# A change to a kernel

A Trainium2 kernel in raw Bass for eight cores. Each change is traced through the code before it is run; then its result is given, and at the end why.

## The inputs

From the reference program:

~~~python
kernel_name = 'mk_seq_preln_d1_jaxref_2048_1afed4'
def setup_inputs(seed: int = 0):
    np.random.seed(seed)
    _w = jnp.asarray
    def _L0_attn_setup():
        import jax, jax.numpy as jnp
        import numpy as np
        HEADS = 16
        key = jax.random.key(seed)
        ks = jax.random.split(key, 5)
        B, T, D = (2, 2048, 2048)
        s = 0.02
        return {'x': jax.random.normal(ks[0], (B, T, D), dtype=jnp.float32), 'Wq': jax.random.normal(ks[1], (D, D), dtype=jnp.float32) * s, 'Wk': jax.random.normal(ks[2], (D, D), dtype=jnp.float32) * s, 'Wv': jax.random.normal(ks[3], (D, D), dtype=jnp.float32) * s, 'Wo': jax.random.normal(ks[4], (D, D), dtype=jnp.float32) * s}
    _L0_attn_in = _L0_attn_setup()
    def _L0_ffn_setup():
        import jax, jax.numpy as jnp
        import numpy as np
        NORM_EPS = 1e-05
        def _quant_input(x):
            s = 127.0 / jnp.clip(jnp.max(jnp.abs(x), axis=-1, keepdims=True), 1e-05, None)
            return jnp.clip(jnp.round(x * s), -128.0, 127.0) / s
        def _rmsnorm(x, w, eps):
            return x * jax.lax.rsqrt(jnp.mean(x * x, axis=-1, keepdims=True) + eps) * w
        key = jax.random.key(seed)
        k0, k1, k2 = jax.random.split(key, 3)
        dim, hidden = (2048, 5632)
        x = jax.random.normal(k0, (4, 2048, dim), dtype=jnp.float32)
        w13 = jax.random.normal(k1, (2 * hidden, dim), dtype=jnp.float32) * 0.02
        w2 = jax.random.normal(k2, (dim, hidden), dtype=jnp.float32) * 0.02
        norm_w = jnp.ones((hidden,), dtype=jnp.float32)
        return {'x': x, 'w13': w13, 'w2': w2, 'norm_w': norm_w}
    _L0_ffn_in = _L0_ffn_setup()
    _d = {
        "L0_attn_x": _L0_attn_in["x"],
        "L0_attn_Wq": _L0_attn_in["Wq"],
        "L0_attn_Wk": _L0_attn_in["Wk"],
        "L0_attn_Wv": _L0_attn_in["Wv"],
        "L0_attn_Wo": _L0_attn_in["Wo"],
        "L0_ffn_w13": _L0_ffn_in["w13"],
        "L0_ffn_w2": _L0_ffn_in["w2"],
        "L0_ffn_norm_w": _L0_ffn_in["norm_w"],
    }
    _x0 = _d["L0_attn_x"]
    _d["L0_attn_x"] = jax.random.normal(jax.random.fold_in(jax.random.key(seed), 1), (4, 2048, 2048), dtype=_x0.dtype)
    del _x0
    return _d
~~~

## The kernel

This version passes the check below. Parts that the changes do not touch are left out, as marked.

~~~python
import contextlib
import numpy as np
import concourse.bass as bass
import concourse.mybir as mybir
from concourse.alu_op_type import AluOpType
from concourse.bass_utils import run_bass_kernel_spmd
F32 = mybir.dt.float32
BF16 = mybir.dt.bfloat16
AF = mybir.ActivationFunctionType
AX = mybir.AxisListType
ADD = AluOpType.add
SUB = AluOpType.subtract
MUL = AluOpType.mult
MAXOP = AluOpType.max
EPS = 1e-5
MAGIC = 12582912.0
RSCALE = 1.0 / 32.0
T, D, H, F = 2048, 2048, 16, 5632
TQ = T // 2
NB = T // 128
NQB = TQ // 128
DC = D // 128
FB = F // 128
NP = FB // 11
ISC = 1.0 / float(np.sqrt(T))
KIB = 1024
BASE = 16512
STEPS = []
for _i in range(NQB):
    if _i < 4:
        STEPS.append((_i, _i * 128, 512))
    STEPS.append((_i, max(512, _i * 128), TQ))
NS = len(STEPS)
FIRST = [k for k in range(NS) if STEPS[k][1] == STEPS[k][0] * 128]
PRE = []
for _b in range(NB):
    PRE.append([("V", 0, _b)])
    if _b % 4 == 3:
        PRE[_b].append(("K", 0, _b // 4))
        if _b // 4 < 2:
            PRE[_b].append(("Q", 0, _b // 4))
PRE[NB - 1].append(("S", 0, 0))
MAIN = []
for _h in range(H):
    m = []
    if _h < H - 1:
        m += [("K", _h + 1, 0), ("K", _h + 1, 2), ("Q", _h + 1, 0),
              ("Q", _h + 1, 1), ("K", _h + 1, 1), ("K", _h + 1, 3)]
        g = _h // 4
        if g < 3 and _h % 4 < 3:
            lo, hi = ((0, 6), (6, 11), (11, 16))[_h % 4]
            m += [("V", g + 1, b) for b in range(lo, hi)]
            if _h % 4 == 2:
                m.append(("S", g + 1, 0))
    else:
        m += [("O", 0, 0), ("O", 1, 0)]
    MAIN.append(m)
UNITS = {"V": 16, "K": 16, "Q": 16, "S": 14, "O": 15}
TILES = [x for seg in PRE for x in seg] + [x for m in MAIN for x in m]
INDEX = {x: n for n, x in enumerate(TILES)}
def last_index(kind, a):
    return max(n for x, n in INDEX.items() if x[0] == kind and x[1] == a)
def fill_counts(h):
    total = sum(UNITS[x[0]] for x in MAIN[h])
    return [(k + 1) * total // NS - k * total // NS for k in range(NS)]
def tiles_done(h, k):
    upto = sum(fill_counts(h)[:k + 1])
    before = upto - fill_counts(h)[k]
    out, at = [], 0
    for x in MAIN[h]:
        at += UNITS[x[0]]
        if before < at <= upto:
            out.append(x)
    return out
FT = [(0, 0), (1, 0), (0, 1), (1, 1)]
# ... lines 76 to 78 left out
NT = len(FT)
LAST_OF_HALF = [max(t for t in range(NT) if FT[t][1] == hf) for hf in range(2)]
LAST_OF_FB = [max(t for t in range(NT) if FT[t][0] == fb) for fb in range(FB)]
def build_program():
    nc = bass.Bass("TRN2", target_bir_lowering=False)
    xt_d = nc.dram_tensor("xt", [T, D], F32, kind="ExternalInput").ap()
    wqk_d = nc.dram_tensor("wqk", [H, 128, 2 * D], F32, kind="ExternalInput").ap()
    wv_d = nc.dram_tensor("wv", [4, 128, DC * 512], F32, kind="ExternalInput").ap()
    wo_d = nc.dram_tensor("wo", [4, 128, DC * 512], F32, kind="ExternalInput").ap()
    w13_d = nc.dram_tensor("w13", [FB, 128, 2 * D], F32, kind="ExternalInput").ap()
    w2_d = nc.dram_tensor("w2", [4, 128, FB * 512], F32, kind="ExternalInput").ap()
    nw_d = nc.dram_tensor("nw", [128, FB], F32, kind="ExternalInput").ap()
    id_d = nc.dram_tensor("ident", [128, 128], F32, kind="ExternalInput").ap()
    mask_d = nc.dram_tensor("masks", [128, 256], F32, kind="ExternalInput").ap()
    out_d = nc.dram_tensor("out", [TQ, D], F32, kind="ExternalOutput").ap()
    x1sp_d = nc.dram_tensor("x1sp", [TQ, D], F32, kind="ExternalOutput").ap()
    def place(name, offset, cols, dtype):
        return nc.alloc_sbuf_tensor_at(name, [128, cols], dtype, offset=BASE + offset)
    identb = place("identb", 0, 128, BF16)
    identf = place("identf", 256, 128, F32)
    masks = place("masks_sb", 768, 256, F32)
    onesb = place("onesb", 1792, 128, BF16)
    onesf = place("onesf", 2048, 128, F32)
    ind = place("ind", 2560, 64, BF16)
    cnt = place("cnt", 2688, 8, F32)
    epsc = place("epsc", 2720, 1, F32)
    nw = place("nw_sb", 2752, FB, F32)
    nw2 = place("nw2", 3904, FB, F32)
    bst = [place(f"bst{i}", 2944 + 96 * i, 24, F32) for i in range(2)]
    vsuf = [place(f"vsuf{i}", 3136 + 128 * i, 32, F32) for i in range(2)]
    cols = place("cols", 3392, 128, F32)
# ... lines 110 to 130 left out
    wv = place("wv_sb", 116 * KIB, DC * 512, BF16)
# ... lines 132 to 137 left out
    eb = [place(f"eb{i}", (188 + 2 * i) * KIB, 1024, BF16) for i in range(3)]
    xin = [place(f"xin{i}", (68 + 8 * i) * KIB, D, F32) for i in range(3)]
    xhat = [place(f"xhat{i}", (92 + 4 * i) * KIB, D, BF16) for i in range(2)]
    wo = [place("wo0", 100 * KIB, DC * 512, BF16), place("wo1", 116 * KIB, DC * 512, BF16),
          place("wo2", 36 * KIB, DC * 512, BF16), place("wo3", 52 * KIB, DC * 512, BF16)]
    xqfm = place("xqfm", 4 * KIB, DC * TQ, BF16)
    x1s = [place(f"x1s{i}", (148 + 8 * i) * KIB, D, F32) for i in range(3)]
    yb = place("yb", 132 * KIB, D, F32)
    xq = [place(f"xq{i}", (140 + 4 * i) * KIB, D, BF16) for i in range(2)]
    xres = [place(f"xres{i}", (202 + 2 * i) * KIB, 512, F32) for i in range(2)]
    arena = place("arena", 36 * KIB, FB * TQ, BF16)
    mxacc = place("mxacc", 124 * KIB, TQ, F32)
    sqacc = place("sqacc", 128 * KIB, TQ, F32)
    slab = [place(f"slab{i}", o * KIB, 2 * D, BF16) for i, o in enumerate((194, 186, 132, 140))]
    rt = [place(f"rt{i}", (172 + 2 * i) * KIB, 512, F32) for i in range(2)]
    ut = [place(f"ut{i}", (176 + 2 * i) * KIB, 512, F32) for i in range(2)]
# ... lines 154 to 163 left out
    PS = es.enter_context(nc.psum_tensor("PS", [128, 4096], F32))
    PSb = PS[:].bitcast(BF16)
    sem = lambda name: es.enter_context(nc.semaphore(name))
    def bank(b, w=512):
        return PS[:, b * 512: b * 512 + w]
    d_const = sem("d_const")
    d_constb = sem("d_constb")
    d_x = [sem(f"d_x{i}") for i in range(3)]
    d_wv = sem("d_wv")
    d_wqk = [sem(f"d_wqk{i}") for i in range(2)]
    d_wo = [sem(f"d_wo{i}") for i in range(4)]
    d_xres = [sem(f"d_xres{i}") for i in range(2)]
    d_sp = [sem(f"d_sp{i}") for i in range(3)]
    d_w13 = [sem(f"d_w13{i}") for i in range(4)]
    d_w2 = [sem(f"d_w2{i}") for i in range(NW2)]
    d_x1r = [sem(f"d_x1r{i}") for i in range(4)]
    d_out = [sem(f"d_out{i}") for i in range(4)]
    g_const = sem("g_const")
    g_acc = sem("g_acc")
    a_sd = sem("a_sd")
    a_xh = sem("a_xh")
    a_pj = sem("a_pj")
    a_exp = sem("a_exp")
    a_sd2 = sem("a_sd2")
    a_y = sem("a_y")
    a_z = sem("a_z")
    a_r = sem("a_r")
    a_sq = sem("a_sq")
    a_sd4 = sem("a_sd4")
    v_stat = sem("v_stat")
    v_rs = sem("v_rs")
    v_ev = sem("v_ev")
    v_mask = sem("v_mask")
    v_pvu = sem("v_pvu")
    v_att = sem("v_att")
    v_wo = sem("v_wo")
    v_st2 = sem("v_st2")
    v_rs2 = sem("v_rs2")
# ... lines 202 to 212 left out
    p_t = sem("p_t")
    p_pj = sem("p_pj")
    p_s = sem("p_s")
    p_pv = sem("p_pv")
    p_wo = sem("p_wo")
# ... lines 218 to 222 left out
    p_w2 = sem("p_w2")
    ST1_AT, BC1_AT = 5, 11
    PASSES = [(e, hf) for e in range(4) for hf in range(2)]
    blk = es.enter_context(nc.Block())
    @blk.sync
    def sync_program(sy):
        sy.dma_start(xin[0][:], xt_d[0:128, :]).then_inc(d_x[0], 16)
        sy.dma_start(identf[:], id_d[:]).then_inc(d_const, 16)
        sy.dma_start(masks[:], mask_d[:]).then_inc(d_const, 16)
        sy.dma_start(nw[:], nw_d[:]).then_inc(d_const, 16)
        for b in range(1, NB):
            if b >= 3:
                sy.wait_ge(a_xh, b - 2)
            sy.dma_start(xin[b % 3][:], xt_d[b * 128:(b + 1) * 128, :]).then_inc(d_x[b % 3], 16)
        for n in range(NQB * 4):
            tc, e = divmod(n, 4)
            if n >= 2:
                sy.wait_ge(v_wo, n - 1)
            sy.dma_start(xres[n % 2][:], xt_d[tc * 128:(tc + 1) * 128, e * 512:(e + 1) * 512]
                         ).then_inc(d_xres[n % 2], 16)
            if e == 1 and tc >= 1:
                sy.wait_ge(v_wo, 4 * tc)
                sy.dma_start(x1sp_d[(tc - 1) * 128:tc * 128, :], x1s[(tc - 1) % 3][:]
                             ).then_inc(d_sp[(tc - 1) % 3], 16)
        sy.wait_ge(v_wo, 4 * NQB)
        sy.dma_start(x1sp_d[(NQB - 1) * 128:NQB * 128, :], x1s[(NQB - 1) % 3][:]
                     ).then_inc(d_sp[(NQB - 1) % 3], 16)
        for i in range(3):
            sy.wait_ge(d_sp[i], 16 * len(range(i, NQB, 3)))
        sy.wait_ge(p_f, 2 * NT)
        idx = 0
        for p, (e, hf) in enumerate(PASSES):
            for j in range(4):
                tc = hf * 4 + j
                if idx >= 4:
                    sy.wait_ge(v_o, idx - 3)
                sy.dma_start(x1r[idx % 4][:], x1sp_d[tc * 128:(tc + 1) * 128, e * 512:(e + 1) * 512]
                             ).then_inc(d_x1r[idx % 4], 16)
                if idx >= 3:
                    o = idx - 3
                    oe, ohf = PASSES[o // 4]
                    otc = ohf * 4 + o % 4
                    sy.wait_ge(v_o, o + 1)
                    sy.dma_start(out_d[otc * 128:(otc + 1) * 128, oe * 512:(oe + 1) * 512],
                                 ot[o % 4][:]).then_inc(d_out[o % 4], 16)
                idx += 1
        for o in range(idx - 3, idx):
            oe, ohf = PASSES[o // 4]
            otc = ohf * 4 + o % 4
            sy.wait_ge(v_o, o + 1)
            sy.dma_start(out_d[otc * 128:(otc + 1) * 128, oe * 512:(oe + 1) * 512],
                         ot[o % 4][:]).then_inc(d_out[o % 4], 16)
        for i in range(4):
            sy.wait_ge(d_out[i], 16 * (idx // 4))
    @blk.gpsimd
    def gpsimd_program(g):
        g.dma_start(identb[:], id_d[:]).then_inc(d_constb, 16)
        g.dma_start(wv[:], wv_d[0]).then_inc(d_wv, 16)
        g.dma_start(wqk[0][:], wqk_d[0]).then_inc(d_wqk[0], 16)
        g.dma_start(wqk[1][:], wqk_d[1]).then_inc(d_wqk[1], 16)
        g.memset(onesb[:], 1.0)
        g.memset(onesf[:], 1.0)
        g.memset(epsc[:], EPS)
        g.memset(ind[:], 0.0)
        g.drain()
        for i in range(1, NQB):
            g.memset(ind[:, i * 8:i * 8 + i], 1.0)
        for j in range(NQB):
            g.memset(cnt[:, j:j + 1], 128.0 * (NB - 2 - 2 * j))
        g.drain()
        g.memset(cols[:, 126:128], 0.0).then_inc(g_const, 1)
        g.wait_ge(p_pj, last_index("V", 0) + 1)
        g.dma_start(wv[:], wv_d[1]).then_inc(d_wv, 16)
        for h in range(2, H):
            g.wait_ge(p_pj, max(last_index("K", h - 2), last_index("Q", h - 2)) + 1)
            g.dma_start(wqk[h % 2][:], wqk_d[h]).then_inc(d_wqk[h % 2], 16)
            if h in (4, 8):
                g.wait_ge(p_pj, last_index("V", h // 4) + 1)
                g.dma_start(wv[:], wv_d[h // 4 + 1]).then_inc(d_wv, 16)
            if h == 12:
                g.wait_ge(p_pj, last_index("V", 3) + 1)
                g.dma_start(wo[1][:], wo_d[1]).then_inc(d_wo[1], 16)
            if h == 13:
                g.wait_ge(p_pv, 12 * NS)
                g.dma_start(wo[0][:], wo_d[0]).then_inc(d_wo[0], 16)
        g.wait_ge(p_pj, max(last_index("K", H - 1), last_index("Q", H - 1)) + 1)
        g.dma_start(wo[2][:], wo_d[2]).then_inc(d_wo[2], 16)
        g.dma_start(wo[3][:], wo_d[3]).then_inc(d_wo[3], 16)
        g.wait_ge(p_pv, H * NS)
        g.dma_start(slab[0][:], w13_d[0]).then_inc(d_w13[0], 16)
        g.wait_ge(v_att, 2 * H)
        g.dma_start(slab[1][:], w13_d[1]).then_inc(d_w13[1], 16)
        g.wait_ge(p_t2, 2 * NQB)
        g.dma_start(slab[2][:], w13_d[2]).then_inc(d_w13[2], 16)
        g.dma_start(slab[3][:], w13_d[3]).then_inc(d_w13[3], 16)
        for t, (fb, hf) in enumerate(FT):
# ... lines 319 to 322 left out
            else:
                g.wait_ge(g_acc, t)
                g.tensor_tensor(acc, acc, sq[t % 2][:], op=ADD).then_inc(g_acc, 1)
            for nxt in range(4, FB):
                if LAST_OF_FB[nxt - 4] == t:
                    g.wait_ge(p_f, 2 * t + 2)
                    g.dma_start(slab[nxt % 4][:], w13_d[nxt]).then_inc(d_w13[nxt % 4], 16)
            if t in (40, 44):
                pc = (t - 40) // 4
                g.wait_ge(v_xq, 2 * NQB)
                for i in range(3):
                    g.wait_ge(d_sp[i], 16 * len(range(i, NQB, 3)))
                g.dma_start(w2s[pc][:], w2_d[0][:, pc * 5632:(pc + 1) * 5632]).then_inc(d_w2[pc], 16)
        for pc in range(2, 4 * NP):
# ... lines 337 to 349 left out
    def tensor_program(t):
        def project(n):
            kind, a, b = TILES[n]
            pb = n % 2
            if n >= 2:
                t.wait_ge(a_pj, n - 1)
            if kind == "V":
                t.wait_ge(d_wv, 16 * (a + 1))
                if a == 0:
                    t.wait_ge(v_ev, 2 * b + 2)
                for c in range(DC):
                    ins = t.matmul(bank(pb), lnx[:, c * T + b * 128:c * T + b * 128 + 128],
                                   wv[:, c * 512:c * 512 + 512], start=(c == 0), stop=(c == DC - 1))
                    if c == DC - 1:
                        ins.then_inc(p_pj, 1)
                    yield
            elif kind in ("K", "Q"):
                t.wait_ge(d_wqk[a % 2], 16 * (a // 2 + 1))
                if a == 0:
                    t.wait_ge(v_ev, 8 * b + 8)
                w0 = D if kind == "K" else 0
                for c in range(DC):
                    ins = t.matmul(bank(pb), wqk[a % 2][:, w0 + c * 128:w0 + c * 128 + 128],
                                   lnx[:, c * T + b * 512:c * T + b * 512 + 512],
                                   start=(c == 0), stop=(c == DC - 1))
                    if c == DC - 1:
                        ins.then_inc(p_pj, 1)
                    yield
            elif kind == "S":
                t.wait_ge(a_pj, n)
                k = 0
                for hh in range(4):
                    for i in range(1, NQB):
                        for blkno in (i, NQB + i):
                            ins = t.matmul(PS[:, pb * 512 + hh * 8:pb * 512 + hh * 8 + 8],
                                           vt[a % 2][:, blkno * 512 + hh * 128:blkno * 512 + hh * 128 + 128],
                                           ind[:, i * 8:i * 8 + 8],
                                           start=(k == 0), stop=(k == 55), skip_group_check=True)
                            k += 1
                            if k == 56:
                                ins.then_inc(p_pj, 1)
                            if k % 4 == 0:
                                yield
            else:
                t.wait_ge(d_wo[a], 16)
                t.wait_ge(v_att, 2 * (H - 2) + 1)
                for c in range(DC - 1):
                    t.matmul(bank(pb), att[:, c * TQ:c * TQ + 128],
                             wo[a][:, c * 512:c * 512 + 512], start=(c == 0), stop=False)
                    yield
        def transposes1(b):
            t.wait_ge(a_xh, b + 1)
            if b >= 2:
                t.wait_ge(v_ev, 2 * b - 2)
            for half in range(2):
                bo = (4 + 2 * (b % 2) + half) * 1024
                for i in range(8):
                    c = half * 8 + i
                    ins = t.transpose(PSb[:, bo + i * 128:bo + i * 128 + 128],
                                      xhat[b % 2][:, c * 128:c * 128 + 128], identb[:])
                ins.then_inc(p_t, 1)
        t.wait_ge(d_constb, 16)
        t.wait_ge(g_const, 1)
        transposes1(0)
        n = 0
        for b in range(NB):
            if b + 1 < NB:
                transposes1(b + 1)
            for _ in PRE[b]:
                for _u in project(n):
                    pass
                n += 1
        def fill_stream(first):
            for m in range(first, len(TILES)):
                yield from project(m)
        stream = fill_stream(n)
        for h in range(H):
            hh, vb = h % 4, vt[(h // 4) % 2]
            for k, (i, lo, hi) in enumerate(STEPS):
                K = h * NS + k
                w = hi - lo
                half = lo // 512
                if k == 0:
                    t.wait_ge(a_pj, max(last_index("K", h), last_index("Q", h)) + 1)
                    if h % 4 == 0:
                        t.wait_ge(a_pj, INDEX[("S", h // 4, 0)] + 1)
                t.wait_ge(a_exp, K)
                t.matmul(bank(2, w), kf[h % 2][:, i * 128:i * 128 + 128],
                         qf[h % 2][:, lo:hi], start=True, stop=True)
                t.matmul(bank(3, w), kf[h % 2][:, TQ + i * 128:TQ + i * 128 + 128],
                         qf[h % 2][:, lo:hi], start=True, stop=True).then_inc(p_s, 1)
                for _ in range(fill_counts(h)[k]):
                    next(stream)
                t.wait_ge(a_exp, K + 1)
                if i == 0 and h >= 1:
                    t.wait_ge(v_pvu, 2 * h - 1 + half)
                o0 = lo - half * 512
                last = (i == (3 if half == 0 else 7))
                e = eb[K % 3]
                for x in range(2):
# ... lines 450 to 457 left out
        def transposes2(tc):
            t.wait_ge(v_xqr, tc + 1)
            if tc >= 2:
                t.wait_ge(v_xq, 2 * tc - 2)
            else:
                t.wait_ge(v_pvu, 2 * H)
            for half in range(2):
                bo = (4 + 2 * (tc % 2) + half) * 1024
                for i in range(8):
                    c = half * 8 + i
                    ins = t.transpose(PSb[:, bo + i * 128:bo + i * 128 + 128],
                                      xq[tc % 2][:, c * 128:c * 128 + 128], identb[:])
                ins.then_inc(p_t2, 1)
        for tc in range(NQB):
            for e in range(4):
                n = tc * 4 + e
                t.wait_ge(d_wo[e], 16)
                if n in (2, 3):
                    t.wait_ge(a_exp, H * NS)
                if n >= 4:
                    t.wait_ge(v_wo, n - 3)
                for c in range(DC - 1 if n < 2 else 0, DC):
                    if c == DC - 1:
                        t.wait_ge(v_att, 2 * H - 1 if tc < 4 else 2 * H)
                    elif c == 0:
                        t.wait_ge(v_att, 2 * H - 3 if tc < 4 else 2 * H - 2)
                    ins = t.matmul(bank(n % 4), att[:, c * TQ + tc * 128:c * TQ + tc * 128 + 128],
                                   wo[e][:, c * 512:c * 512 + 512], start=(c == 0), stop=(c == DC - 1))
                ins.then_inc(p_wo, 1)
            if tc >= 1:
                transposes2(tc - 1)
        def stats_transposes(hf, b0):
            t.wait_ge(v_mx, LAST_OF_HALF[hf] + 1)
            for j in range(4):
                t.transpose(PS[:, b0 * 512 + j * 128:b0 * 512 + j * 128 + 128],
                            mxacc[:, hf * 512 + j * 128:hf * 512 + j * 128 + 128], identf[:])
            t.wait_ge(g_acc, LAST_OF_HALF[hf] + 1)
            for j in range(4):
                ins = t.transpose(PS[:, (b0 + 1) * 512 + j * 128:(b0 + 1) * 512 + j * 128 + 128],
                                  sqacc[:, hf * 512 + j * 128:hf * 512 + j * 128 + 128], identf[:])
            ins.then_inc(p_st, 1)
        def broadcast(hf, b0):
            t.wait_ge(v_dg, hf + 1)
            t.matmul(bank(b0), onesf[:], dg[:], start=True, stop=True).then_inc(p_bc, 1)
        t.wait_ge(d_const, 48)
        for ti, (fb, hf) in enumerate(FT):
            b0 = 2 * (ti % 4)
            t.wait_ge(d_w13[fb % 4], 16 * (fb // 4 + 1))
            t.wait_ge(v_xq, NQB if hf == 0 else 2 * NQB)
            if ti < 2:
                t.wait_ge(v_wo, 4 * NQB)
            elif ti < 4:
                t.wait_ge(v_xq, 2 * NQB)
            else:
                t.wait_ge(a_r, ti - 3)
                t.wait_ge(v_u, ti - 3)
            if ti == NT - 1:
                t.wait_ge(v_bc, 1)
            for x in range(2):
                for c in range(DC):
                    ins = t.matmul(bank(b0 + x), slab[fb % 4][:, x * D + c * 128:x * D + c * 128 + 128],
                                   xqfm[:, c * TQ + hf * 512:c * TQ + hf * 512 + 512],
                                   start=(c == 0), stop=(c == DC - 1))
                ins.then_inc(p_f, 1)
            if ti == 0:
                transposes2(NQB - 1)
            if ti == NT - 3:
                stats_transposes(0, 6)
            if ti == NT - 2:
                broadcast(0, 6)
        for p, (e, hf) in enumerate(PASSES):
            if p == 0:
# ... lines 530 to 535 left out
            order = ([(f, j) for f in range(FB) for j in range(4)] if p < len(PASSES) - 1
                     else [(f, j) for j in range(4) for f in range(FB)])
            for f, j in order:
                pc = e * NP + f // 11
# ... lines 540 to 561 left out
    def scalar_program(s):
        def evacuate(x):
            kind, a, b = x
            n = INDEX[x]
            pb = n % 2
            s.wait_ge(p_pj, n + 1)
            if kind == "V":
                s.activation(vt[a % 2][:, b * 512:b * 512 + 512], bank(pb), AF.Copy).then_inc(a_pj, 1)
            elif kind == "K":
                s.activation(kf[a % 2][:, b * 512:b * 512 + 512], bank(pb), AF.Copy).then_inc(a_pj, 1)
            elif kind == "Q":
                s.activation(qf[a % 2][:, b * 512:b * 512 + 512], bank(pb), AF.Copy).then_inc(a_pj, 1)
            else:
                if a >= 2:
                    s.wait_ge(v_pvu, 8 * (a - 1))
                s.activation(vsuf[a % 2][:], bank(pb, 32), AF.Copy).then_inc(a_pj, 1)
        s.wait_ge(g_const, 1)
        for b in range(NB + 2):
            if b < NB:
                s.wait_ge(v_stat, b + 1)
                s.activation(sd[b % 2], mv[b % 2][:, 1:2], AF.Sqrt, bias=epsc[:]).then_inc(a_sd, 1)
                s.wait_ge(v_rs, b + 1)
                if b >= 2:
                    s.wait_ge(p_t, 2 * b - 2)
                s.activation(xhat[b % 2][:], xin[b % 3][:], AF.Identity, bias=nmr[b % 2],
                             scale=rstd[b % 2]).then_inc(a_xh, 1)
            if b >= 2:
                for x in PRE[b - 2]:
                    evacuate(x)
        for h in range(H):
            for k, (i, lo, hi) in enumerate(STEPS):
                K = h * NS + k
                w = hi - lo
                s.wait_ge(p_s, K + 1)
                if k in FIRST:
                    s.wait_ge(v_mask, h * NQB + i + 1)
                if K >= 3:
                    s.wait_ge(p_pv, K - 2)
# ... lines 600 to 605 left out
        for tc in range(NQB):
            s.wait_ge(v_st2, tc + 1)
            s.activation(sd[tc % 2], mv[tc % 2][:, 1:2], AF.Sqrt, bias=epsc[:]).then_inc(a_sd2, 1)
            s.wait_ge(v_rs2, tc + 1)
            if tc >= 1:
                s.wait_ge(v_xqr, tc)
            s.activation(yb[:], x1s[tc % 3][:], AF.Identity, bias=nmr[tc % 2],
                         scale=rstd[tc % 2]).then_inc(a_y, 1)
            s.wait_ge(v_s1, tc + 1)
            s.activation(yb[:], yb[:], AF.Copy, scale=s1[tc % 2]).then_inc(a_z, 1)
        def square(ti):
            fb, hf = FT[ti]
            s.wait_ge(v_g, ti + 1)
            if ti >= 2:
                s.wait_ge(g_acc, ti - 1)
                s.wait_ge(v_mx, ti - 1)
            s.activation(sq[ti % 2][:], arena[:, fb * TQ + hf * 512:fb * TQ + hf * 512 + 512],
                         AF.Square).then_inc(a_sq, 1)
        for ti in range(NT):
            s.wait_ge(p_f, 2 * ti + 1)
            if ti >= 2:
                s.wait_ge(v_g, ti - 1)
            s.activation(rt[ti % 2][:], bank(2 * (ti % 4)), AF.Relu, scale=RSCALE).then_inc(a_r, 1)
            if ti >= 1:
                square(ti - 1)
            if ti == NT - 2:
                s.wait_ge(v_ms, 1)
                s.activation(mt4, mx4, AF.Sqrt)
                s.activation(sd4, ms4, AF.Sqrt, bias=epsc[:]).then_inc(a_sd4, 1)
        square(NT - 1)
        s.wait_ge(v_ms, 2)
        s.activation(mt4, mx4, AF.Sqrt)
        s.activation(sd4, ms4, AF.Sqrt, bias=epsc[:]).then_inc(a_sd4, 1)
    @blk.vector
    def vector_program(v):
        lnx3 = lnx[:].rearrange("p (c w) -> p c w", w=T)
        v.wait_ge(g_const, 1)
        v.wait_ge(d_const, 48)
        v.tensor_tensor(nw2[:], nw[:], nw[:], op=MUL)
        def evac_t1(b):
            for half in range(2):
                v.wait_ge(p_t, 2 * b + half + 1)
                bo = (4 + 2 * (b % 2) + half) * 1024
                v.tensor_copy(lnx3[:, half * 8:half * 8 + 8, b * 128:b * 128 + 128],
                              PSb[:, bo:bo + 1024].rearrange("p (c w) -> p c w", w=128)).then_inc(v_ev, 1)
        def moments(x, i, landed):
            for e in range(4):
                landed(e)
                v.bn_stats(bst[i][:, 6 * e:6 * e + 6], x[:, e * 512:e * 512 + 512])
            v.drain()
            return v.bn_aggr(mv[i], bst[i][:])
        def shift_scale(i):
            v.reciprocal(rstd[i], sd[i])
            v.drain()
            return v.scalar_tensor_tensor(nmr[i], mv[i][:, 0:1], -1.0, rstd[i], op0=MUL, op1=MUL)
        for b in range(NB):
            v.wait_ge(d_x[b % 3], 16 * (b // 3 + 1))
            if b >= 2:
                v.wait_ge(a_xh, b - 1)
            moments(xin[b % 3], b % 2, lambda e: None).then_inc(v_stat, 1)
            if b >= 1:
                evac_t1(b - 1)
            v.wait_ge(a_sd, b + 1)
            shift_scale(b % 2).then_inc(v_rs, 1)
        evac_t1(NB - 1)
        def head_sums(h, half):
            g = h // 4
            last = 6 if half == 0 else NS - 1
            v.wait_ge(p_pv, h * NS + last + 1)
            if h % 4 == 0:
                v.wait_ge(a_pj, INDEX[("S", g, 0)] + 1)
            suf = vsuf[g % 2][:, (h % 4) * 8 + half * 4:(h % 4) * 8 + half * 4 + 4]
            v.tensor_tensor(pvu[half][:].rearrange("p (j w) -> p j w", w=128),
                            bank(4 + half).rearrange("p (j w) -> p j w", w=128),
                            suf.unsqueeze(2).to_broadcast([128, 4, 128]), op=ADD)
            v.tensor_tensor(zs[half][:].rearrange("p (j w) -> p j w", w=128),
                            bank(6 + half).rearrange("p (j w) -> p j w", w=128),
                            cnt[:, half * 4:half * 4 + 4].unsqueeze(2).to_broadcast([128, 4, 128]),
                            op=ADD).then_inc(v_pvu, 1)
        def head_recip(half, piece):
            if piece == 0:
                v.drain()
            v.reciprocal(rz[half][:, piece * 256:piece * 256 + 256],
                         zs[half][:, piece * 256:piece * 256 + 256])
        def head_out(h, half):
            v.drain()
            v.tensor_tensor(att[:, h * TQ + half * 512:h * TQ + half * 512 + 512],
                            pvu[half][:], rz[half][:], op=MUL).then_inc(v_att, 1)
        mask3 = masks[:].rearrange("p (x w) -> p x w", x=2)
        for h in range(H):
            for k, (i, lo, hi) in enumerate(STEPS):
                if k not in FIRST:
                    continue
                v.wait_ge(p_s, h * NS + k + 1)
                s3 = PS[:, 1024:2048].rearrange("p (x w) -> p x w", x=2)[:, :, 0:128]
                v.tensor_tensor(s3, s3, mask3, op=MUL).then_inc(v_mask, 1)
                if i == 0 and h >= 1:
                    head_sums(h - 1, 1)
# ... lines 704 to 717 left out
        def evac_t2(tc):
            xq3 = xqfm[:].rearrange("p (c w) -> p c w", w=TQ)
            for half in range(2):
                v.wait_ge(p_t2, 2 * tc + half + 1)
                bo = (4 + 2 * (tc % 2) + half) * 1024
                v.tensor_copy(xq3[:, half * 8:half * 8 + 8, tc * 128:tc * 128 + 128],
                              PSb[:, bo:bo + 1024].rearrange("p (c w) -> p c w", w=128)).then_inc(v_xq, 1)
        def row_scale(tc):
            v.wait_ge(a_y, tc + 1)
            v.reduce_max(mx1, yb[:], axis=AX.X, apply_absolute_value=True)
            v.drain()
            v.tensor_scalar(rs1[:, tc:tc + 1], mx1, EPS, 1.0 / 127.0, op0=MAXOP, op1=MUL)
            v.drain()
            v.reciprocal(s1[tc % 2], rs1[:, tc:tc + 1]).then_inc(v_s1, 1)
        def round_row(tc):
            v.wait_ge(a_z, tc + 1)
            if tc >= 2:
                v.wait_ge(p_t2, 2 * tc - 2)
            v.tensor_scalar(xq[tc % 2][:], yb[:], MAGIC, MAGIC, op0=ADD, op1=SUB).then_inc(v_xqr, 1)
        for tc in range(NQB):
            x1 = x1s[tc % 3]
            for e in range(4):
                n = tc * 4 + e
                v.wait_ge(p_wo, n + 1)
                v.wait_ge(d_xres[n % 2], 16 * (n // 2 + 1))
                if e == 0 and tc >= 3:
                    v.wait_ge(a_y, tc - 2)
                    v.wait_ge(d_sp[tc % 3], 16 * (tc // 3))
                v.tensor_tensor(x1[:, e * 512:e * 512 + 512], bank(n % 4), xres[n % 2][:],
                                op=ADD).then_inc(v_wo, 1)
                if tc >= 1 and e == 0:
                    row_scale(tc - 1)
                if tc >= 1 and e == 1:
                    round_row(tc - 1)
                v.wait_ge(v_wo, n + 1)
                v.bn_stats(bst[tc % 2][:, 6 * e:6 * e + 6], x1[:, e * 512:e * 512 + 512])
            v.drain()
            v.bn_aggr(mv[tc % 2], bst[tc % 2][:]).then_inc(v_st2, 1)
            v.wait_ge(a_sd2, tc + 1)
            shift_scale(tc % 2).then_inc(v_rs2, 1)
            if tc >= 1:
                evac_t2(tc - 1)
        row_scale(NQB - 1)
        round_row(NQB - 1)
        v.drain()
        v.tensor_tensor(t3, rs1, rs1, op=MUL)
        v.drain()
        v.scalar_tensor_tensor(t3, t3, 1.0 / (RSCALE * RSCALE), rs1, op0=MUL, op1=MUL)
        def gate(ti):
            fb, hf = FT[ti]
            g0 = arena[:, fb * TQ + hf * 512:fb * TQ + hf * 512 + 512]
            v.wait_ge(a_r, ti + 1)
            v.wait_ge(p_f, 2 * ti + 2)
            v.tensor_tensor(ut[ti % 2][:], bank(2 * (ti % 4) + 1), rt[ti % 2][:], op=MUL).then_inc(v_u, 1)
            if ti >= 1:
                peak(ti - 1)
            v.wait_ge(v_u, ti + 1)
            v.tensor_tensor(g0, ut[ti % 2][:], rt[ti % 2][:], op=MUL).then_inc(v_g, 1)
        def peak(ti):
            fb, hf = FT[ti]
            acc = mxacc[:, hf * 512:hf * 512 + 512]
            v.wait_ge(a_sq, ti + 1)
            if fb == 0:
                v.tensor_scalar(acc, sq[ti % 2][:], nw2[:, 0:1], None, op0=MUL).then_inc(v_mx, 1)
            else:
                v.wait_ge(v_mx, ti)
                v.scalar_tensor_tensor(acc, sq[ti % 2][:], nw2[:, fb:fb + 1], acc,
                                       op0=MUL, op1=MAXOP).then_inc(v_mx, 1)
        def scales(hf, b0):
            h4 = slice(hf * 4, hf * 4 + 4)
# ... lines 788 to 792 left out
            v.drain()
            v.tensor_tensor(ms4, ms4, t3[:, h4], op=MUL).then_inc(v_ms, 1)
            v.wait_ge(a_sd4, hf + 1)
            v.reciprocal(ri4, sd4)
# ... lines 797 to 812 left out
        def spread(hf, b0):
            v.wait_ge(p_bc, hf + 1)
            v.tensor_copy(sbc[:, hf * 512:hf * 512 + 512], bank(b0)).then_inc(v_bc, 1)
        nq = [0]
        def quantize(hf, f0, f1):
            for f in range(f0, f1 + 1):
                g0 = lambda x: arena[:, x * TQ + hf * 512:x * TQ + hf * 512 + 512]
                if f < f1:
                    v.scalar_tensor_tensor(zt[(hf * FB + f) % 3][:], g0(f), nw[:, f:f + 1],
                                           sbc[:, hf * 512:hf * 512 + 512], op0=MUL, op1=MUL)
                if f > f0:
                    v.drain()
                    v.tensor_scalar(g0(f - 1), zt[(hf * FB + f - 1) % 3][:], MAGIC, MAGIC,
                                    op0=ADD, op1=SUB).then_inc(v_q, 1)
                    nq[0] += 1
        def result(idx):
            p = idx // 4
            e, hf = PASSES[p]
            j = idx % 4
            tc = hf * 4 + j
            v.wait_ge(p_o, idx + 1)
            v.wait_ge(d_x1r[idx % 4], 16 * (idx // 4 + 1))
            if idx >= 4:
                v.wait_ge(d_out[idx % 4], 16 * (idx // 4))
            v.scalar_tensor_tensor(ot[idx % 4][:], bank(4 * (p % 2) + j), rs2[:, tc:tc + 1],
                                   x1r[idx % 4][:], op0=MUL, op1=ADD).then_inc(v_o, 1)
        gate(0)
        evac_t2(NQB - 1)
        for ti in range(1, NT - 2):
# ... lines 842 to 862 left out
_PROG = []
def _get_prog():
    if not _PROG:
        _PROG.append(build_program())
    return _PROG[0]
def make_inputs(x, Wq, Wk, Wv, Wo, w13, w2, norm_w, n_cores=8):
    def rows_to_partitions(w, n):
        c = w.shape[0] // 128
        return np.ascontiguousarray(
            w.reshape(c, 128, w.shape[1] // n, n).transpose(2, 1, 0, 3)
        ).reshape(w.shape[1] // n, 128, c * n)
    wqk = np.ascontiguousarray(np.concatenate(
        [rows_to_partitions(Wq, 128), rows_to_partitions(Wk, 128)], axis=2))
    wv = rows_to_partitions(Wv, 512)
# ... lines 877 to 881 left out
    nw = np.ascontiguousarray(np.asarray(norm_w).reshape(FB, 128).T)
# ... lines 883 to 914 left out
~~~

## The check

Each version is built for the chip and then run in the instruction-level simulator with its race detector on. The run must end, and the outputs must be finite and agree with the reference within bounds. A version can fail by a data race, a semaphore race, a deadlock, NaN or inf, wrong values, a read of memory that it has not written, or a refusal by the build. The simulator fills memory that was never written with NaN and refuses most reads of bytes that still belong to an earlier tile.

## Change 1, to the kernel above

~~~diff
--- before.py
+++ after.py
@@ -39,19 +39,18 @@
         PRE[_b].append(("K", 0, _b // 4))
         if _b // 4 < 2:
             PRE[_b].append(("Q", 0, _b // 4))
-PRE[NB - 1].append(("S", 0, 0))
 MAIN = []
 for _h in range(H):
     m = []
     if _h < H - 1:
         m += [("K", _h + 1, 0), ("K", _h + 1, 2), ("Q", _h + 1, 0),
               ("Q", _h + 1, 1), ("K", _h + 1, 1), ("K", _h + 1, 3)]
+        if _h % 4 == 0:
+            m.insert(1, ("S", _h // 4, 0))
         g = _h // 4
         if g < 3 and _h % 4 < 3:
             lo, hi = ((0, 6), (6, 11), (11, 16))[_h % 4]
             m += [("V", g + 1, b) for b in range(lo, hi)]
-            if _h % 4 == 2:
-                m.append(("S", g + 1, 0))
     else:
         m += [("O", 0, 0), ("O", 1, 0)]
     MAIN.append(m)
@@ -144,7 +143,7 @@
     x1s = [place(f"x1s{i}", (148 + 8 * i) * KIB, D, F32) for i in range(3)]
     yb = place("yb", 132 * KIB, D, F32)
     xq = [place(f"xq{i}", (140 + 4 * i) * KIB, D, BF16) for i in range(2)]
-    xres = [place(f"xres{i}", (202 + 2 * i) * KIB, 512, F32) for i in range(2)]
+    xres = [place(f"xres{i}", (200 + 2 * i) * KIB, 512, F32) for i in range(3)]
     arena = place("arena", 36 * KIB, FB * TQ, BF16)
     mxacc = place("mxacc", 124 * KIB, TQ, F32)
     sqacc = place("sqacc", 128 * KIB, TQ, F32)
@@ -169,16 +168,17 @@
     d_const = sem("d_const")
     d_constb = sem("d_constb")
     d_x = [sem(f"d_x{i}") for i in range(3)]
+    d_wv0 = [sem(f"d_wv0{i}") for i in range(4)]
     d_wv = sem("d_wv")
+    d_x0 = [sem(f"d_x0{i}") for i in range(4)]
     d_wqk = [sem(f"d_wqk{i}") for i in range(2)]
     d_wo = [sem(f"d_wo{i}") for i in range(4)]
-    d_xres = [sem(f"d_xres{i}") for i in range(2)]
+    d_xres = [sem(f"d_xres{i}") for i in range(3)]
     d_sp = [sem(f"d_sp{i}") for i in range(3)]
     d_w13 = [sem(f"d_w13{i}") for i in range(4)]
     d_w2 = [sem(f"d_w2{i}") for i in range(NW2)]
     d_x1r = [sem(f"d_x1r{i}") for i in range(4)]
     d_out = [sem(f"d_out{i}") for i in range(4)]
-    g_const = sem("g_const")
     g_acc = sem("g_acc")
     a_sd = sem("a_sd")
     a_xh = sem("a_xh")
@@ -190,6 +190,7 @@
     a_r = sem("a_r")
     a_sq = sem("a_sq")
     a_sd4 = sem("a_sd4")
+    v_const = sem("v_const")
     v_stat = sem("v_stat")
     v_rs = sem("v_rs")
     v_ev = sem("v_ev")
@@ -226,20 +227,23 @@
     blk = es.enter_context(nc.Block())
     @blk.sync
     def sync_program(sy):
-        sy.dma_start(xin[0][:], xt_d[0:128, :]).then_inc(d_x[0], 16)
-        sy.dma_start(identf[:], id_d[:]).then_inc(d_const, 16)
-        sy.dma_start(masks[:], mask_d[:]).then_inc(d_const, 16)
-        sy.dma_start(nw[:], nw_d[:]).then_inc(d_const, 16)
+        for e in range(4):
+            sy.dma_start(xin[0][:, e * 512:e * 512 + 512], xt_d[0:128, e * 512:e * 512 + 512]
+                         ).then_inc(d_x0[e], 16)
         for b in range(1, NB):
             if b >= 3:
                 sy.wait_ge(a_xh, b - 2)
+            if b == 4:
+                sy.dma_start(identf[:], id_d[:]).then_inc(d_const, 16)
+                sy.dma_start(masks[:], mask_d[:]).then_inc(d_const, 16)
+                sy.dma_start(nw[:], nw_d[:]).then_inc(d_const, 16)
             sy.dma_start(xin[b % 3][:], xt_d[b * 128:(b + 1) * 128, :]).then_inc(d_x[b % 3], 16)
         for n in range(NQB * 4):
             tc, e = divmod(n, 4)
-            if n >= 2:
-                sy.wait_ge(v_wo, n - 1)
-            sy.dma_start(xres[n % 2][:], xt_d[tc * 128:(tc + 1) * 128, e * 512:(e + 1) * 512]
-                         ).then_inc(d_xres[n % 2], 16)
+            if n >= 3:
+                sy.wait_ge(v_wo, n - 2)
+            sy.dma_start(xres[n % 3][:], xt_d[tc * 128:(tc + 1) * 128, e * 512:(e + 1) * 512]
+                         ).then_inc(d_xres[n % 3], 16)
             if e == 1 and tc >= 1:
                 sy.wait_ge(v_wo, 4 * tc)
                 sy.dma_start(x1sp_d[(tc - 1) * 128:tc * 128, :], x1s[(tc - 1) % 3][:]
@@ -277,20 +281,12 @@
     @blk.gpsimd
     def gpsimd_program(g):
         g.dma_start(identb[:], id_d[:]).then_inc(d_constb, 16)
-        g.dma_start(wv[:], wv_d[0]).then_inc(d_wv, 16)
+        for q in range(4):
+            g.dma_start(wv[:, q * 2048:(q + 1) * 2048],
+                        wv_d[0][:, q * 2048:(q + 1) * 2048]).then_inc(d_wv0[q], 16)
         g.dma_start(wqk[0][:], wqk_d[0]).then_inc(d_wqk[0], 16)
+        g.wait_ge(p_pj, 8)
         g.dma_start(wqk[1][:], wqk_d[1]).then_inc(d_wqk[1], 16)
-        g.memset(onesb[:], 1.0)
-        g.memset(onesf[:], 1.0)
-        g.memset(epsc[:], EPS)
-        g.memset(ind[:], 0.0)
-        g.drain()
-        for i in range(1, NQB):
-            g.memset(ind[:, i * 8:i * 8 + i], 1.0)
-        for j in range(NQB):
-            g.memset(cnt[:, j:j + 1], 128.0 * (NB - 2 - 2 * j))
-        g.drain()
-        g.memset(cols[:, 126:128], 0.0).then_inc(g_const, 1)
         g.wait_ge(p_pj, last_index("V", 0) + 1)
         g.dma_start(wv[:], wv_d[1]).then_inc(d_wv, 16)
         for h in range(2, H):
@@ -354,10 +350,13 @@
             if n >= 2:
                 t.wait_ge(a_pj, n - 1)
             if kind == "V":
-                t.wait_ge(d_wv, 16 * (a + 1))
-                if a == 0:
+                if a > 0:
+                    t.wait_ge(d_wv, 16 * a)
+                else:
                     t.wait_ge(v_ev, 2 * b + 2)
                 for c in range(DC):
+                    if a == 0 and c % 4 == 0:
+                        t.wait_ge(d_wv0[c // 4], 16)
                     ins = t.matmul(bank(pb), lnx[:, c * T + b * 128:c * T + b * 128 + 128],
                                    wv[:, c * 512:c * 512 + 512], start=(c == 0), stop=(c == DC - 1))
                     if c == DC - 1:
@@ -376,7 +375,7 @@
                         ins.then_inc(p_pj, 1)
                     yield
             elif kind == "S":
-                t.wait_ge(a_pj, n)
+                t.wait_ge(a_pj, last_index("V", a) + 1)
                 k = 0
                 for hh in range(4):
                     for i in range(1, NQB):
@@ -409,7 +408,7 @@
                                       xhat[b % 2][:, c * 128:c * 128 + 128], identb[:])
                 ins.then_inc(p_t, 1)
         t.wait_ge(d_constb, 16)
-        t.wait_ge(g_const, 1)
+        t.wait_ge(v_const, 1)
         transposes1(0)
         n = 0
         for b in range(NB):
@@ -432,7 +431,7 @@
                 if k == 0:
                     t.wait_ge(a_pj, max(last_index("K", h), last_index("Q", h)) + 1)
                     if h % 4 == 0:
-                        t.wait_ge(a_pj, INDEX[("S", h // 4, 0)] + 1)
+                        t.wait_ge(a_pj, last_index("V", h // 4) + 1)
                 t.wait_ge(a_exp, K)
                 t.matmul(bank(2, w), kf[h % 2][:, i * 128:i * 128 + 128],
                          qf[h % 2][:, lo:hi], start=True, stop=True)
@@ -484,7 +483,7 @@
                     ins = t.matmul(bank(n % 4), att[:, c * TQ + tc * 128:c * TQ + tc * 128 + 128],
                                    wo[e][:, c * 512:c * 512 + 512], start=(c == 0), stop=(c == DC - 1))
                 ins.then_inc(p_wo, 1)
-            if tc >= 1:
+            if 1 <= tc < NQB - 1:
                 transposes2(tc - 1)
         def stats_transposes(hf, b0):
             t.wait_ge(v_mx, LAST_OF_HALF[hf] + 1)
@@ -505,7 +504,7 @@
             t.wait_ge(d_w13[fb % 4], 16 * (fb // 4 + 1))
             t.wait_ge(v_xq, NQB if hf == 0 else 2 * NQB)
             if ti < 2:
-                t.wait_ge(v_wo, 4 * NQB)
+                t.wait_ge(v_wo, 4 * NQB - 2 + 2 * ti)
             elif ti < 4:
                 t.wait_ge(v_xq, 2 * NQB)
             else:
@@ -518,9 +517,11 @@
                     ins = t.matmul(bank(b0 + x), slab[fb % 4][:, x * D + c * 128:x * D + c * 128 + 128],
                                    xqfm[:, c * TQ + hf * 512:c * TQ + hf * 512 + 512],
                                    start=(c == 0), stop=(c == DC - 1))
+                    if ti == 0 and x == 0 and c == 7:
+                        transposes2(NQB - 2)
+                    if ti == 1 and x == 1 and c == 7:
+                        transposes2(NQB - 1)
                 ins.then_inc(p_f, 1)
-            if ti == 0:
-                transposes2(NQB - 1)
             if ti == NT - 3:
                 stats_transposes(0, 6)
             if ti == NT - 2:
@@ -575,7 +576,8 @@
                 if a >= 2:
                     s.wait_ge(v_pvu, 8 * (a - 1))
                 s.activation(vsuf[a % 2][:], bank(pb, 32), AF.Copy).then_inc(a_pj, 1)
-        s.wait_ge(g_const, 1)
+        s.wait_ge(v_const, 1)
+        s.activation(cols[:, 124:125], epsc[:], AF.Sqrt)
         for b in range(NB + 2):
             if b < NB:
                 s.wait_ge(v_stat, b + 1)
@@ -639,9 +641,17 @@
     @blk.vector
     def vector_program(v):
         lnx3 = lnx[:].rearrange("p (c w) -> p c w", w=T)
-        v.wait_ge(g_const, 1)
-        v.wait_ge(d_const, 48)
-        v.tensor_tensor(nw2[:], nw[:], nw[:], op=MUL)
+        v.memset(epsc[:], EPS)
+        v.memset(onesb[:], 1.0)
+        v.memset(onesf[:], 1.0)
+        v.memset(ind[:], 0.0)
+        v.drain()
+        for i in range(1, NQB):
+            v.memset(ind[:, i * 8:i * 8 + i], 1.0)
+        for j in range(NQB):
+            v.memset(cnt[:, j:j + 1], 128.0 * (NB - 2 - 2 * j))
+        v.drain()
+        v.memset(cols[:, 126:128], 0.0).then_inc(v_const, 1)
         def evac_t1(b):
             for half in range(2):
                 v.wait_ge(p_t, 2 * b + half + 1)
@@ -659,15 +669,20 @@
             v.drain()
             return v.scalar_tensor_tensor(nmr[i], mv[i][:, 0:1], -1.0, rstd[i], op0=MUL, op1=MUL)
         for b in range(NB):
-            v.wait_ge(d_x[b % 3], 16 * (b // 3 + 1))
             if b >= 2:
                 v.wait_ge(a_xh, b - 1)
-            moments(xin[b % 3], b % 2, lambda e: None).then_inc(v_stat, 1)
+            if b == 0:
+                moments(xin[0], 0, lambda e: v.wait_ge(d_x0[e], 16)).then_inc(v_stat, 1)
+            else:
+                v.wait_ge(d_x[b % 3], 16 * (b // 3 + (b % 3 > 0)))
+                moments(xin[b % 3], b % 2, lambda e: None).then_inc(v_stat, 1)
             if b >= 1:
                 evac_t1(b - 1)
             v.wait_ge(a_sd, b + 1)
             shift_scale(b % 2).then_inc(v_rs, 1)
         evac_t1(NB - 1)
+        v.wait_ge(d_const, 48)
+        v.tensor_tensor(nw2[:], nw[:], nw[:], op=MUL)
         def head_sums(h, half):
             g = h // 4
             last = 6 if half == 0 else NS - 1
@@ -739,11 +754,11 @@
             for e in range(4):
                 n = tc * 4 + e
                 v.wait_ge(p_wo, n + 1)
-                v.wait_ge(d_xres[n % 2], 16 * (n // 2 + 1))
+                v.wait_ge(d_xres[n % 3], 16 * (n // 3 + 1))
                 if e == 0 and tc >= 3:
                     v.wait_ge(a_y, tc - 2)
                     v.wait_ge(d_sp[tc % 3], 16 * (tc // 3))
-                v.tensor_tensor(x1[:, e * 512:e * 512 + 512], bank(n % 4), xres[n % 2][:],
+                v.tensor_tensor(x1[:, e * 512:e * 512 + 512], bank(n % 4), xres[n % 3][:],
                                 op=ADD).then_inc(v_wo, 1)
                 if tc >= 1 and e == 0:
                     row_scale(tc - 1)
~~~

### Trace

1. Hunks, in order.
   - Tile lists: `("S", g, 0)` leaves PRE and the `_h % 4 == 2` slot. It goes to index 1 of MAIN[0], MAIN[4], MAIN[8] and MAIN[12].
   - `xres`: three 2 KiB buffers from 200 KiB, where there were two from 202 KiB.
   - Semaphores: `d_wv0`, `d_x0`, a third `d_xres` and `v_const` are new; `g_const` is gone.
   - Sync: block 0 of x in four pieces, constants at `b == 4`, xres modulo 3.
   - Pool: first `wv` in four pieces, `wqk[1]` behind `p_pj` 8, memsets removed.
   - Tensor: V waits, S wait, head-start wait, `v_const`, `transposes2` placement, `v_wo` wait of `ti < 2`.
   - Scalar: `v_const`, and a Sqrt into `cols[:, 124:125]`.
   - Vector: the memsets, x waits, `nw2` moved, xres modulo 3.

2. S tiles. Does each one follow its V tiles and precede its reader? S of group 0 is the second tile of MAIN[0], after all of PRE. It waits `a_pj >= last_index("V", 0) + 1`, so `vt[0]` is evacuated. Its bank is n % 2, guarded by `t.wait_ge(a_pj, n - 1)`. Group 1's V tiles end in MAIN[2] and its S comes in MAIN[4]. Before `vsuf` is read, `head_sums` waits `a_pj >= INDEX[("S", g, 0)] + 1` at h % 4 == 0. When S of group 2 is evacuated into `vsuf[0]`, `v_pvu >= 8` says heads 0 to 3 have read it. V of group 2 overwrites `vt[0]` in heads 4 to 6, and S of group 0 was read in head 0. The order holds.

3. Can the head 0 wait deadlock? PE's `k == 0` wait is now for the last V, which is in PRE and evacuated by scalar before its head loop. S then comes from the stream within head 0. Its 14 units are in `fill_counts` through UNITS, and `tiles_done` counts the same list. The scalar lines that call it are left out. No cycle is visible.

4. x block 0 and the counts of `d_x`. `d_x[0]` is first incremented at b = 3. The wait is 16*(b//3 + (b%3 > 0)): b=1 gives 16, b=2 gives 16, b=3 gives 16, b=15 gives 80. Loads 3, 6, 9, 12 and 15 make five increments, or 80. Block 0 waits each `d_x0[e]` before its `bn_stats`. The counts agree.

5. Constants. `epsc`, `onesb`, `onesf` and `ind` zeros come first, then a drain, the `ind` ones and `cnt`, a drain, and the memset that increments `v_const`. Tensor and scalar wait for it. Vector reads `cnt` itself, far later. `nw2` waits `d_const` 48, as does the masking after it in program order, and PE's `identf` use has its own wait of 48. Scalar's Sqrt into column 124 reads `epsc` behind `v_const`. Who else owns column 124 is in a left-out part, so that is not judged.

6. `wv` pieces. c % 4 == 0 waits `d_wv0[c // 4]`; piece q holds columns q*2048 on, which is four c of 512. V with a > 0 waits 16*a on `d_wv`, whose first increment is now `wv_d[1]`. `wqk[1]` behind `p_pj` 8 is met in PRE, well ahead of head 1's tiles.

7. `transposes2`. Tile 6 runs inside ti=0 after c=7, in banks 4 and 5, while ti=0 accumulates in banks 0 and 1. Tile 7 runs inside ti=1 in banks 6 and 7, while ti=1 uses 2 and 3. FT[0] and FT[1] are both hf=0 and read xqfm of tc 0 to 3, covered by `v_xq >= 8`. Does ti=1 wait on something behind itself? It waits `v_xqr` 8 and `v_xq` 12, which come from round_row(7) and evac_t2(5), both before `gate(0)`. ti=2 waits `v_xq` 16, from evac_t2(7) after `gate(0)`, and that gate needs `p_f` 2 from ti=0. `ti < 2` waits `v_wo` 30 then 32, releasing banks 0 and 1 (n=28, 29) and then 2 and 3. No hang.

8. xres counts. Load n waits `v_wo >= n - 2`, so the reader of n-3 is finished. Vector waits 16*(n//3 + 1): n=0 gives 16, n=3 gives 32, n=31 gives 176 on `d_xres[1]`, which has loads 1, 4, ..., 31, eleven. The semaphores agree.

9. The xres address. Now `xres[0]` is 200 to 202 KiB, `xres[1]` 202 to 204, `xres[2]` 204 to 206. The top is 16512 + 206*1024 = 227456 bytes, below 229376. What lies at 200 KiB? `slab[0]` is placed at 194 KiB with `2 * D` BF16 columns: 4096*2 = 8192 bytes, 194 to 202 KiB. So `xres[0]` is the last 2 KiB of `slab[0]`, BF16 columns 3072 to 4095. Before the change xres began at 202, exactly after it.

10. Are the two uses separated in time? Pool issues `g.dma_start(slab[0][:], w13_d[0])` after `g.wait_ge(p_pv, H * NS)`, the end of attention, with no wait on `v_wo` or `d_xres`. Sync writes `xres[0]` at n=0 right after the x loads, and at n=3, 6, ..., 30 after `v_wo >= n - 2`, with no wait on `d_w13[0]`. Vector reads `xres[0]` at n=0, 3, ..., 30 behind `p_wo` and `d_xres`. PE's wait for `d_w13[0]` comes at ti=0, after all the Wo matmuls. Nothing orders the slab load against the xres write at n=3, or against vector's read at n=0. The Trainium skill's DMA page says two DMAs are ordered only by a wait on the first one's completion semaphore, so queue positions do not help.

11. Consequences beyond ordering. If the slab load lands first, the loads n=3 to 30 leave fp32 x bytes in `slab[0]` where ti=0, x=1, c=8 to 15 reads weights of hidden block 0. Values would then be wrong or even non-finite. If it lands late, x residual rows read by vector are weights instead. Either way no schedule keeps both contents. Early use of 200 KiB by `xres[0]` at n=0 during attention may also meet left-out buffers; that is not judged.

12. Weighing. Steps 2 to 8 close on printed lines, but for the left-out scalar lines of step 3 and column 124 in step 5. Steps 9 and 10 leave an overlap of `xres[0]` and `slab[0]` with unordered DMA writes and vector reads. The race detector would see this at the end of attention or during the Wo phase, before the output comparison could report the wrong values. The forecast is a data race, with wrong values as the runner-up.

Verdict before the run: it fails with a data race (chance of passing: 3 in 100).

### Result

The version failed with a data race.

~~~text
RaceCondition: Single-core race (core 0)
WRITE(slab0_100) without proper synchronization with prior op WRITE(xres0_94) that updates d_xres0 to 16, but this WRITE only waited on d_xres0 >= 0. Both are SDMA packets (numbered per (queue, engine) ring, over the whole run, in the order their producers registered them): prior is packets on HWDGE queue of SP (qSPDynamicHW) engines 0,1,2,3,4,5,6,7,8,9,10,11,12,13,14,15 (#22 on engine 0); current is packets on SWDGE queue 0 (qPoolDynamic) engines 0,1,2,3,4,5,6,7,8,9,10,11,12,13,14,15 (#28 on engine 0): different DMA queues, and nothing but a waited semaphore orders packets across queues. Reme [cut]
Prior Instruction I-168 :  SP DMACopy out=[dt.float32@xres0_94_set:[[512, 128], [1, 512]]] in=[dt.float32@xt_set:[[2048, 128], [1, 512]]] queue=qSPDynamicHW mode=Copy oob_is_err=True cce_op=AluOpType.bypass single_packet=False ant_dge_precooked=True  update:S[d_xres0]+=16
Current Instruction I-429 :  PL DMACopy out=[dt.bfloat16@slab0_100_set:[[4096, 128], [1, 4096]]] in=[dt.float32@w13_set:[[4096, 128], [1, 4096]]] queue=qPoolDynamic mode=Copy oob_is_err=True cce_op=AluOpType.bypass single_packet=False ant_dge_precooked=False  update:S[d_w130]+=16
~~~

## Trying a fix

Steps 9 and 10 found it: `slab0_100` (I-429) overwrites `xres0_94` (I-168) at 200 to 202 KiB with no wait on `d_xres0`. The message is cut. The slab load needs `v_wo` 31, vector's read at n=30; 206 KiB cannot hold another buffer.

~~~diff
--- before.py
+++ after.py
@@ -306,4 +306,5 @@
         g.dma_start(wo[3][:], wo_d[3]).then_inc(d_wo[3], 16)
         g.wait_ge(p_pv, H * NS)
+        g.wait_ge(v_wo, 4 * NQB - 1)
         g.dma_start(slab[0][:], w13_d[0]).then_inc(d_w13[0], 16)
         g.wait_ge(v_att, 2 * H)
~~~

`v_wo` 31 follows vector's waits on every `d_xres[0]` load and its last `xres[0]` read, so the slab write comes after both. All `wo` loads are issued earlier, so Pool's wait closes no cycle; `slab[1]` follows before ti=1. No race was reported at 200 KiB during attention, so a left-out overlap is unlikely. The moved `transposes2` calls, untested until now, are the main remaining risk. Chance of passing: 90 in 100.

The patched version passed the check.

The run confirms that `v_wo` at 31 orders the slab load after every use of `xres[0]`, and that the check finds no second fault; the patched version was not run on a chip. The patch cures the fault and keeps three buffers. It gives up nearly all of the overlap of both first slab loads with the Wo phase. `slab[1]` does not need that wait: its `v_att` wait and load could stand before it.

## Why change 1 failed

The rule that decides is in the message and in the Trainium skill's DMA page: being issued on different queues orders no two DMAs; a waited completion semaphore, directly or through a chain of waits, does. Here the chain runs from `d_xres[0]` through vector to `v_wo`. In the passing kernel the `xres` base of 202 KiB, exactly where `slab[0]` ends, protected these lines, so they needed no such wait.

A chip could be harmed too (not run). Loads n=3 to 30 of `xres[0]` follow `v_wo`, and nothing holds them clear of the slab load. Unless the slab load lands after vector's read at n=30, a later xres load overwrites weights that PE reads at `ti` 0, or the slab load overwrites x values that vector still needs.

The trace in hindsight. Steps 9 and 10 decided it. The pair in the message is the write at n=0, while step 10 named the write at n=3 and the read at n=0: the same overlap and the same missing wait.

Step 11 is false in "no schedule keeps both contents". A slab load landing after vector's read at n=30 keeps both, since `ti` 0 waits `d_w13[0]`. The patched version enforces that order and passes.

Step 3 (scalar's `tiles_done` calls), step 5 (column 124) and step 11 (other buffers at 200 KiB) left doubts on left-out lines. The patched version keeps the changed lines behind all three and passes, which settles them for the simulator only.

To carry over. When a change adds a buffer at a hand-placed SBUF address, or changes its base or size, compute the byte range of every buffer around it, and for each overlap find what orders the two uses. For DMAs on different queues, that is a chain of waited semaphores.
